# A change to a kernel

A Trainium2 kernel in Tile for eight cores. Each change is traced through the code before it is run; then its result is given, and at the end why.

## The reference

~~~python
import numpy as np
import jax
import jax.numpy as jnp
def _softmax(x, axis=-1):
    return jax.nn.softmax(x, axis=axis)
def _gelu(x):
    return jax.nn.gelu(x, approximate=True)
def _silu(x):
    return jax.nn.silu(x)
def _sigmoid(x):
    return jax.nn.sigmoid(x)
def _layernorm(x, axis=-1, eps=1e-05):
    m = jnp.mean(x, axis=axis, keepdims=True)
    v = jnp.var(x, axis=axis, keepdims=True)
    return (x - m) / jnp.sqrt(v + eps)
def _scatter_add(tgt, idx, src, axis=0):
    return tgt.at[idx].add(src)
def _segment_sum(src, seg, n):
    return jax.ops.segment_sum(src, seg, n)
kernel_name = 'mk_prb_d1_jaxref_r4_178328'
def setup_float32(seed: int=0):
    np.random.seed(seed)
    _w = jnp.asarray
    def _L0_attn_setup():
        import jax, jax.numpy as jnp
        import numpy as np
        B, T, C = (64, 64, 256)
        N_HEAD, HEAD_SIZE, KV_RANK = (16, 64, 128)
        BLOCK_SIZE = 64
        key = jax.random.key(0)
        ks = jax.random.split(key, 5)
        HD = N_HEAD * HEAD_SIZE
        def init(k, shape):
            fan_in = shape[0]
            bound = 1.0 / np.sqrt(fan_in)
            return jax.random.uniform(k, shape, jnp.float32, -bound, bound)
        return {'x': jax.random.normal(ks[0], (B, T, C), jnp.float32), 'w_kv_down': init(ks[1], (C, KV_RANK)), 'w_kv_up': init(ks[2], (KV_RANK, 2 * HD)), 'w_q': init(ks[3], (C, HD)), 'w_out': init(ks[4], (HD, C))}
    _L0_attn_in = _L0_attn_setup()
    def _L0_ffn_setup():
        import jax, jax.numpy as jnp
        import numpy as np
        H = 256
        I = 128
        E = 8
        K = 2
        SI = I * 2
        B, S = (2, 256)
        def _mlp(x, gw, uw, dw):
            return jax.nn.silu(x @ gw.T) * (x @ uw.T) @ dw.T
        key = jax.random.key(0)
        ks = jax.random.split(key, 9)
        s = 0.02
        return {'x': jax.random.normal(ks[0], (B, S, H), jnp.float32), 'gate_w': jax.random.normal(ks[1], (E, H), jnp.float32) * s, 'lb_bias': jnp.zeros((E,), jnp.float32), 'expert_gate_w': jax.random.normal(ks[2], (E, I, H), jnp.float32) * s, 'expert_up_w': jax.random.normal(ks[3], (E, I, H), jnp.float32) * s, 'expert_down_w': jax.random.normal(ks[4], (E, H, I), jnp.float32) * s, 'shared_gate_w': jax.random.normal(ks[5], (SI, H), jnp.float32) * s, 'shared_up_w': jax.random.normal(ks[6], (SI, H), jnp.float32) * s, 'shared_down_w': jax.random.normal(ks[7], (H, SI), jnp.float32) * s}
    _L0_ffn_in = _L0_ffn_setup()
    _d = {'L0_attn_x': _L0_attn_in['x'], 'L0_attn_w_kv_down': _L0_attn_in['w_kv_down'], 'L0_attn_w_kv_up': _L0_attn_in['w_kv_up'], 'L0_attn_w_q': _L0_attn_in['w_q'], 'L0_attn_w_out': _L0_attn_in['w_out'], 'L0_ffn_gate_w': _L0_ffn_in['gate_w'], 'L0_ffn_lb_bias': _L0_ffn_in['lb_bias'], 'L0_ffn_expert_gate_w': _L0_ffn_in['expert_gate_w'], 'L0_ffn_expert_up_w': _L0_ffn_in['expert_up_w'], 'L0_ffn_expert_down_w': _L0_ffn_in['expert_down_w'], 'L0_ffn_shared_gate_w': _L0_ffn_in['shared_gate_w'], 'L0_ffn_shared_up_w': _L0_ffn_in['shared_up_w'], 'L0_ffn_shared_down_w': _L0_ffn_in['shared_down_w']}
    _x0 = _d['L0_attn_x']
    _d['L0_attn_x'] = jax.random.normal(jax.random.fold_in(jax.random.key(0), 1), (8, 512, 256), dtype=_x0.dtype)
    del _x0
    return _d
def reference_float32(L0_attn_x, L0_attn_w_kv_down, L0_attn_w_kv_up, L0_attn_w_q, L0_attn_w_out, L0_ffn_gate_w, L0_ffn_lb_bias, L0_ffn_expert_gate_w, L0_ffn_expert_up_w, L0_ffn_expert_down_w, L0_ffn_shared_gate_w, L0_ffn_shared_up_w, L0_ffn_shared_down_w):
    def _L0_attn_ref(x, w_kv_down, w_kv_up, w_q, w_out):
        import jax, jax.numpy as jnp
        import numpy as np
        B, T, C = (64, 64, 256)
        N_HEAD, HEAD_SIZE, KV_RANK = (16, 64, 128)
        BLOCK_SIZE = 64
        Bx, Tx, Cx = x.shape
        HD = N_HEAD * HEAD_SIZE
        latent_kv = x @ w_kv_down
        kv = latent_kv @ w_kv_up
        k, v = (kv[..., :HD], kv[..., HD:])
        k = k.reshape(Bx, Tx, N_HEAD, HEAD_SIZE)
        v = v.reshape(Bx, Tx, N_HEAD, HEAD_SIZE)
        q = (x @ w_q).reshape(Bx, Tx, N_HEAD, HEAD_SIZE)
        scale = HEAD_SIZE ** (-0.5)
        att = jnp.einsum('bqhd,bkhd->bhqk', q, k) * scale
        causal = jnp.tril(jnp.ones((Tx, Tx), dtype=bool))
        att = jnp.where(causal, att, -jnp.inf)
        att = jax.nn.softmax(att, axis=-1)
        y = jnp.einsum('bhqk,bkhd->bqhd', att, v)
        y = y.reshape(Bx, Tx, HD)
        return y @ w_out
    def _L0_ffn_ref(x, gate_w, lb_bias, expert_gate_w, expert_up_w, expert_down_w, shared_gate_w, shared_up_w, shared_down_w):
        import jax, jax.numpy as jnp
        import numpy as np
        H = 256
        I = 128
        E = 8
        K = 2
        SI = I * 2
        B, S = (2, 256)
        def _mlp(x, gw, uw, dw):
            return jax.nn.silu(x @ gw.T) * (x @ uw.T) @ dw.T
        b, s, h = x.shape
        xf = x.reshape(-1, h)
        logits = xf @ gate_w.T + lb_bias
        scores = jax.nn.sigmoid(logits.astype(jnp.float32))
        topw, topi = jax.lax.top_k(scores, K)
        topw = (topw / (topw.sum(-1, keepdims=True) + 1e-08)).astype(x.dtype)
        out = jnp.zeros_like(xf)
        for e in range(E):
            m = topi == e
            sel = m.any(axis=-1)
            cnt = m.sum()
            wmean = (topw * m).sum() / jnp.maximum(cnt, 1).astype(topw.dtype)
            y = _mlp(xf, expert_gate_w[e], expert_up_w[e], expert_down_w[e])
            out = out + jnp.where(sel[:, None], y * wmean, jnp.zeros((), x.dtype))
        out = out.reshape(b, s, h)
        out = out + _mlp(x, shared_gate_w, shared_up_w, shared_down_w)
        return out
    x = L0_attn_x
    xn = _layernorm(x, axis=-1)
    x = x + _L0_attn_ref(xn, L0_attn_w_kv_down, L0_attn_w_kv_up, L0_attn_w_q, L0_attn_w_out) + _L0_ffn_ref(xn, L0_ffn_gate_w, L0_ffn_lb_bias, L0_ffn_expert_gate_w, L0_ffn_expert_up_w, L0_ffn_expert_down_w, L0_ffn_shared_gate_w, L0_ffn_shared_up_w, L0_ffn_shared_down_w)
    return x
_drawn_inputs = setup_float32
def setup_float32(seed=0):
    import zlib
    import numpy as np
    out = dict(_drawn_inputs(seed))
    spreads = {'L0_ffn_lb_bias': (0.0, 0.8)}
    factors = {'L0_attn_w_q': 32.606,
     'L0_ffn_gate_w': 7.838,
     'L0_ffn_expert_gate_w': 6.781,
     'L0_ffn_expert_up_w': 6.696,
     'L0_ffn_expert_down_w': 6.707,
     'L0_ffn_shared_gate_w': 3.38,
     'L0_ffn_shared_up_w': 3.345,
     'L0_ffn_shared_down_w': 3.349,
     'L0_attn_w_kv_down': 4.183,
     'L0_attn_w_kv_up': 3.732,
     'L0_attn_w_out': 3.748}
    for name, (base, spread) in spreads.items():
        noise = np.random.default_rng([zlib.crc32(name.encode()), seed]).standard_normal(out[name].shape)
        drawn = base * np.exp(spread * noise) if base else spread * noise
        out[name] = jnp.asarray(drawn.astype(out[name].dtype))
    for name, factor in factors.items():
        out[name] = (out[name] * factor).astype(out[name].dtype)
    return out
def setup_inputs():
    return {k: jnp.asarray(v).astype(jnp.bfloat16) for k, v in setup_float32(0).items()}
def reference(**inputs):
    out = reference_float32(**{k: v.astype(jnp.float32) for k, v in inputs.items()})
    return jax.tree.map(lambda v: v.astype(jnp.bfloat16), out)
~~~

## The kernel

This version passes the check below.

~~~python
import ml_dtypes
import numpy as np
import concourse.bass as bass
import concourse.tile as tile
from concourse import mybir
F32 = mybir.dt.float32
F16 = mybir.dt.float16
BF = mybir.dt.bfloat16
ALU = mybir.AluOpType
ACTF = mybir.ActivationFunctionType
AX = mybir.AxisListType
P = 128
NEG = -1.0e30
BIG = 60000.0
ORDER = (3, 1, 0, 2)
THIRDS = (0, 43, 86, 128)
ALL = [list(range(8))]
def _mask_factors():
    left = np.zeros((64, 2, 128), np.float32)
    right = np.zeros((64, 2, 64), np.float32)
    r = np.arange(64)
    right[:, :, :] = np.where(r[None, :] > r[:, None], NEG, 0.0)[:, None, :]
    left[r, 0, r] = 1.0
    left[r[:63], 1, 64 + r[:63]] = 1.0
    left[63, 1, 0:64] = 1.0
    right[63, 1, :] = NEG
    both = np.concatenate([left.reshape(64, -1), right.reshape(64, -1)], axis=1)
    return np.concatenate([both, both], axis=0).astype(ml_dtypes.bfloat16)
def _max_factors():
    left = np.zeros((64, 8, 3, 128), np.float16)
    for i in range(8):
        left[i, i] = 1.0
    for f in range(3):
        c0, c1 = THIRDS[f], THIRDS[f + 1]
        for k in range(c0 + 1, c1):
            left[8 + k - c0 - 1, :, f, k] = BIG
        left[8 + c1 - c0 - 1, :, f, c1:] = BIG
    return left.reshape(64, -1)
def _mask_columns():
    right = np.zeros((128, 2, 64), np.float16)
    for f in range(3):
        c0, c1 = THIRDS[f], THIRDS[f + 1]
        for q in range(c0, c1):
            for k in range(c0 + 1, c1):
                if k > q:
                    right[q, :, 8 + k - c0 - 1] = -BIG
            right[q, :, 8 + c1 - c0 - 1] = -BIG
    return right.reshape(128, 128)
def input_shard_spec():
    eight = ("core_a", "core_b", "hbm")
    return {
        "L0_attn_x": (eight, None, None),
        "L0_ffn_expert_gate_w": (eight, None, None),
        "L0_ffn_expert_up_w": (eight, None, None),
        "L0_ffn_expert_down_w": (eight, None, None),
        "L0_ffn_shared_gate_w": (eight, None),
        "L0_ffn_shared_up_w": (eight, None),
        "L0_ffn_shared_down_w": (eight, None),
    }
def kernel(tc: tile.TileContext, ins: dict, outs: list) -> None:
    with tc.manual_schedule(engines={mybir.EngineType.PE}):
        _body(tc, ins, outs)
def _body(tc, ins, outs):
    nc = tc.nc
    out = outs[0]
    x_d = ins["L0_attn_x"]
    with (
        tc.sbuf_pool(name="const", bufs=1) as cp,
        tc.sbuf_pool(name="work", bufs=2) as wp,
        tc.psum_pool(name="pu", bufs=4) as pu,
    ):
        x_sb = cp.tile([P, 4, 256], BF, name="x_sb")
        xr = x_d[0].rearrange("(t p) c -> p t c", p=P)
        wd = cp.tile([P, 2, 128], BF, name="wd")
        gw = cp.tile([8, 256], BF, name="gw")
        wgu = cp.tile([P, 2, 256], BF, name="wgu")
        wdn = cp.tile([P, 2, 128], BF, name="wdn")
        wsh = cp.tile([32, 3, 256], BF, name="wsh")
        wq = cp.tile([P, 2, 1024], BF, name="wq")
        wup = cp.tile([P, 2048], BF, name="wup")
        lb = cp.tile([P, 8], BF, name="lb")
        cst = cp.tile([P, 2 * 192], BF, name="cst")
        sm = cp.tile([P, 8, 3, P], F16, name="sm")
        wo = cp.tile([P, 8, 256], BF, name="wo")
        nc.vector.memset(lb[:], 0.0)
        nc.sync.dma_start(out=x_sb[:, 0:2], in_=xr[:, 0:2])
        nc.sync.dma_start(out=x_sb[:, 2:4], in_=xr[:, 2:4])
        for k, nm in enumerate(("gate", "up", "down")):
            nc.sync.dma_start(out=wsh[:, k], in_=ins[f"L0_ffn_shared_{nm}_w"][:, :])
        nc.sync.dma_start(out=wd[:], in_=ins["L0_attn_w_kv_down"].rearrange("(k p) r -> p k r", p=P))
        nc.gpsimd.dma_start(out=gw[:], in_=ins["L0_ffn_gate_w"][:, :])
        wqr = ins["L0_attn_w_q"].rearrange("(k p) r -> p k r", p=P)
        nc.sync.dma_start(out=wq[:, :, 0:512], in_=wqr[:, :, 0:512])
        nc.sync.dma_start(out=wup[:, 0:1024], in_=ins["L0_attn_w_kv_up"][:, 0:1024])
        nc.sync.dma_start(out=lb[0:1, :], in_=ins["L0_ffn_lb_bias"].rearrange("(o e) -> o e", o=1))
        nc.sync.dma_start(out=wup[:, 1024:2048], in_=ins["L0_attn_w_kv_up"][:, 1024:2048])
        nc.sync.dma_start(out=wq[:, :, 512:1024], in_=wqr[:, :, 512:1024])
        minus1 = cp.tile([P, 8], F32, name="minus1")
        nc.gpsimd.memset(minus1[:], -1.0)
        warm = cp.tile([P, 512], BF, name="warm")
        nc.vector.memset(warm[:], 0.0)
        idb = cp.tile([P, P], BF, name="idb")
        id16 = cp.tile([P, P], F16, name="id16")
        for t in (idb, id16):
            nc.gpsimd.memset(t[:], 0.0)
            nc.gpsimd.affine_select(out=t[:], in_=t[:], compare_op=ALU.not_equal, fill=1.0, base=0,
                                    pattern=[[-1, P]], channel_multiplier=1)
        m_l = cst[:, 0:256].rearrange("p (f c) -> p f c", f=2)
        m_r = cst[:, 256:384].rearrange("p (f c) -> p f c", f=2)
        eps = cp.tile([P, 1], F32, name="eps")
        nc.vector.memset(eps[:], 1e-5)
        sdum = cp.tile([P, 1], F32, name="sdum")
        nc.scalar.activation(out=sdum[:], in_=eps[:], func=ACTF.Sqrt)
        nc.scalar.dma_start(out=wgu[:, 0], in_=ins["L0_ffn_expert_gate_w"][0])
        nc.scalar.dma_start(out=wgu[:, 1], in_=ins["L0_ffn_expert_up_w"][0])
        nc.scalar.dma_start(out=wdn[:], in_=ins["L0_ffn_expert_down_w"][0].rearrange("(b h) i -> h b i", b=2))
        onesm = cp.tile([P, P], F16, name="onesm")
        nc.vector.memset(onesm[:], 1.0)
        mneg = []
        for k in range(4):
            mneg.append(cp.tile([P, P], F16, name=f"mneg{k}"))
        def warmup(n):
            pwm = pu.tile([P, 2, 512], F32, name="pwm", tag="u")
            for _ in range(n):
                nc.tensor.matmul(pwm[:, 0, :], warm[:, 0:P], warm[:], start=True, stop=True)
        warmup(8)
        warmup(1)
        gwT = cp.tile([P, 2, 8], BF, name="gwT")
        pg = pu.tile([P, 2, 8], BF, name="pg", tag="u")
        for c in range(2):
            nc.tensor.transpose(pg[:, c, :], gw[:, c * P:(c + 1) * P], idb[0:8, 0:8])
        nc.vector.tensor_copy(out=gwT[:], in_=pg[:])
        xnT = cp.tile([P, 2, 512], F16, name="xnT")
        mv = cp.tile([P, 4, 2], F32, name="mv")
        rstd = cp.tile([P, 4, 1], F32, name="rstd")
        xn = cp.tile([P, 4, 256], F16, name="xn")
        for hf in range(2):
            ts = slice(hf * 2, hf * 2 + 2)
            for t in (hf * 2, hf * 2 + 1):
                st = wp.tile([P, 6], F32, name="st", bufs=4)
                nc.vector.bn_stats(out=st[:], in_=x_sb[:, t, :])
                nc.vector.bn_aggr(out=mv[:, t, :], in_=st[:])
            std = wp.tile([P, 2, 1], F32, name="std")
            nc.scalar.activation(out=std[:], in_=mv[:, ts, 1:2], func=ACTF.Sqrt, bias=eps[:])
            nc.vector.reciprocal(out=rstd[:, ts], in_=std[:])
        for hf in range(2):
            pxt = pu.tile([P, 2, 256], F16, name="pxt", tag="u")
            for tt in range(2):
                t = hf * 2 + tt
                nc.vector.tensor_scalar(xn[:, t, :], x_sb[:, t, :], mv[:, t, 0:1], rstd[:, t, 0:1],
                                        ALU.subtract, ALU.mult)
                for c in range(2):
                    nc.tensor.transpose(pxt[:, c, tt * P:(tt + 1) * P], xn[:, t, c * P:(c + 1) * P], id16[:])
            if hf == 0:
                nc.scalar.copy(out=xnT[:, :, 0:256], in_=pxt[:])
            else:
                nc.vector.tensor_copy(out=xnT[:, :, 256:512], in_=pxt[:])
        nc.scalar.activation(out=sdum[:], in_=xnT[:, 0, 255:256], func=ACTF.Exp, scale=0.0)
        row0 = cp.tile([P, P], BF, name="row0")
        nc.vector.memset(row0[:], 0.0)
        nc.vector.memset(row0[0:1, :], 1.0)
        tri = cp.tile([P, 8, 8], F32, name="tri")
        nc.gpsimd.memset(tri[:], 0.0)
        nc.gpsimd.affine_select(out=tri[:], in_=tri[:], compare_op=ALU.is_ge, fill=1.0, base=0,
                                pattern=[[-1, 8], [1, 8]], channel_multiplier=0)
        selb = cp.tile([P, 4, 8], BF, name="selb")
        sel64 = cp.tile([P, 8, P], F16, name="sel64")
        nc.gpsimd.memset(sel64[:], 0.0)
        for b in (0, 64):
            v = sel64[b:b + 64]
            nc.gpsimd.affine_select(out=v, in_=v, compare_op=ALU.not_equal, fill=1.0, base=0,
                                    pattern=[[-1, 8], [0, P]], channel_multiplier=1)
        vaug = cp.tile([P, 4, 16, 65], F16, name="vaug")
        nc.vector.memset(vaug[:, :, :, 64:65], 1.0)
        wall = cp.tile([P, 8, 960], BF, name="wall")
        wshT = cp.tile([P, 4, 256], BF, name="wshT")
        def own_weights():
            pwt = pu.tile([P, 960], BF, name="pwt", tag="u")
            for k in range(2):
                for c in range(2):
                    o = k * 256 + c * P
                    nc.tensor.transpose(pwt[:, o:o + P], wgu[:, k, c * P:(c + 1) * P], idb[:])
            for b in range(2):
                nc.tensor.transpose(pwt[:, 512 + b * P:512 + (b + 1) * P], wdn[:, b, :], idb[:])
            for k in range(3):
                for c in range(2):
                    o = 768 + k * 64 + c * 32
                    nc.tensor.transpose(pwt[:, o:o + 32], wsh[:, k, c * P:(c + 1) * P], idb[0:32, 0:32])
            wown = cp.tile([P, 960], BF, name="wown")
            nc.vector.tensor_copy(out=wown[:], in_=pwt[:])
            with tc.collective(replica_groups=ALL, shared_outs=[wall[:]], sems=1) as cc:
                (rs,) = cc.sems
                inc = cc.remote_dma_broadcast_einops(wall[:], wown[:], remote_sem=rs, repeat="R p f -> S p R f")
                cc.wait_inc(rs, inc, acquire=[wall[:]])
            mcol = nc.inline_tensor(_mask_columns(), name="mask_columns")
            mxf = nc.inline_tensor(_max_factors(), name="max_factors")
            for first in (cst[0:1, 0:1], wo[0:1, 0, 0:1], sm[0:1, 0, 0, 0:1], sm[64:65, 0, 0, 0:1],
                          *(m[0:1, 0:1] for m in mneg)):
                nc.vector.tensor_copy(out=first, in_=wown[0:1, 0:1])
            nc.sync.dma_start(out=cst[:], in_=nc.inline_tensor(_mask_factors(), name="mask_factors")[:, :])
            for k in range(4):
                nc.sync.dma_start(out=mneg[k][:], in_=mcol[:, :])
            for b in (0, 64):
                nc.sync.dma_start(out=sm[b:b + 64].rearrange("p i f k -> p (i f k)"), in_=mxf[:, :])
            nc.sync.dma_start(out=wo[:], in_=ins["L0_attn_w_out"].rearrange("(k p) c -> p k c", p=P))
            for j in range(4):
                nc.gpsimd.tensor_copy(out=wshT[:, j].rearrange("p (r i) -> p r i", r=8),
                                      in_=wall[:, :, 768 + j * 32:768 + (j + 1) * 32])
        own_weights()
        latT = cp.tile([P, 512], F16, name="latT")
        pl = pu.tile([P, 512], F32, name="pl", tag="u")
        for c in range(2):
            nc.tensor.matmul(pl[:], wd[:, c, :], xnT[:, c, :], start=(c == 0), stop=(c == 1))
        nc.vector.tensor_copy(out=latT[:], in_=pl[:])
        qT = cp.tile([P, 8, 512], F16, name="qT")
        kT = cp.tile([P, 8, 512], F16, name="kT")
        def q_unit(i2):
            pq = pu.tile([P, 2, 512], F32, name="pq", tag="u")
            for j in range(2):
                i = i2 * 2 + j
                for c in range(2):
                    nc.tensor.matmul(pq[:, j, :], wq[:, c, i * P:(i + 1) * P], xnT[:, c, :],
                                     start=(c == 0), stop=(c == 1))
            nc.scalar.mul(out=qT[:, i2 * 2:i2 * 2 + 2, :], in_=pq[:], mul=0.125)
        def k_unit(i2):
            pk = pu.tile([P, 2, 512], F32, name="pk", tag="u")
            for j in range(2):
                i = i2 * 2 + j
                nc.tensor.matmul(pk[:, j, :], wup[:, i * P:(i + 1) * P], latT[:], start=True, stop=True)
            if i2 == 3:
                nc.scalar.copy(out=kT[:, i2 * 2:i2 * 2 + 2, :], in_=pk[:])
            else:
                nc.vector.tensor_copy(out=kT[:, i2 * 2:i2 * 2 + 2, :], in_=pk[:])
        def v_unit(t):
            pv = pu.tile([P, 16, 64], F32, name="pv", tag="u")
            for j in range(2):
                nc.tensor.matmul(pv[:, j * 8:(j + 1) * 8, :], latT[:, t * P:(t + 1) * P],
                                 wup[:, 1024 + j * 512:1024 + (j + 1) * 512], start=True, stop=True)
            if t >= 2:
                nc.vector.tensor_copy(out=vaug[:, t, :, 0:64], in_=pv[:])
            else:
                nc.scalar.copy(out=vaug[:, t, :, 0:64], in_=pv[:])
        sc = cp.tile([P, 4, 8], F32, name="sc")
        def logits():
            plg = pu.tile([P, 4, 8], F32, name="plg", tag="u")
            for t in range(4):
                for c in range(2):
                    nc.tensor.matmul(plg[:, t, :], xnT[:, c, t * P:(t + 1) * P], gwT[:, c, :],
                                     start=(t == 0 and c == 0), stop=False, skip_group_check=True)
                nc.tensor.matmul(plg[:, t, :], row0[:], lb[:], start=False, stop=True, skip_group_check=True)
            nc.scalar.activation(out=sc[:], in_=plg[:], func=ACTF.Exp, scale=-1.0)
        def router_a():
            nc.vector.tensor_scalar(sc[:], sc[:], 1.0, None, ALU.add)
            nc.vector.reciprocal(out=sc[:], in_=sc[:])
            sj = sc[:, :, None, :].to_broadcast([P, 4, 8, 8])
            si = sc[:, :, :, None].to_broadcast([P, 4, 8, 8])
            gt = cp.tile([P, 4, 8, 8], F32, name="gt")
            eq = cp.tile([P, 4, 8, 8], F32, name="eq")
            for t in range(4):
                nc.vector.tensor_tensor(eq[:, t], sj[:, t], si[:, t], ALU.is_equal)
                nc.gpsimd.tensor_tensor(eq[:, t], eq[:, t], tri[:], ALU.mult)
                nc.vector.tensor_tensor(gt[:, t], sj[:, t], si[:, t], ALU.is_gt)
            nc.vector.tensor_tensor(gt[:], gt[:], eq[:], ALU.add)
            rank = cp.tile([P, 4, 8], F32, name="rank")
            nc.vector.tensor_reduce(out=rank[:], in_=gt[:], axis=AX.X, op=ALU.add)
            stat = cp.tile([P, 4, 16], F16, name="stat")
            sel = stat[:, :, 8:16]
            nc.vector.tensor_scalar(sel, rank[:], 2.0, None, ALU.is_lt)
            nc.vector.tensor_copy(out=selb[:], in_=sel)
            ws = cp.tile([P, 4, 8], F32, name="ws")
            nc.vector.tensor_tensor(ws[:], sc[:], sel, ALU.mult)
            tsum = cp.tile([P, 4], F32, name="tsum")
            nc.vector.tensor_reduce(out=tsum[:], in_=ws[:], axis=AX.X, op=ALU.add)
            nc.vector.tensor_scalar(tsum[:], tsum[:], 1e-8, None, ALU.add)
            nc.vector.reciprocal(out=tsum[:], in_=tsum[:])
            nc.vector.tensor_tensor(stat[:, :, 0:8], ws[:], tsum[:, :, None].to_broadcast([P, 4, 8]), ALU.mult)
            return stat
        sall = cp.tile([P, 8, 16], F32, name="sall")
        msk = cp.tile([P, 8, 512], BF, name="msk")
        wm = cp.tile([P, 8], F32, name="wm")
        dws = cp.tile([P, 8, 256], BF, name="dws")
        def router_b(stat):
            pst = pu.tile([8, 512], BF, name="pst", tag="u")
            for t in range(4):
                nc.tensor.transpose(pst[:, t * P:(t + 1) * P], selb[:, t, :], idb[:])
            selT = cp.tile([8, 512], BF, name="selT")
            nc.vector.tensor_copy(out=selT[:], in_=pst[:])
            sel_d = nc.dram_tensor("sel_rows", (8, 512), BF, kind="Internal")
            nc.sync.dma_start(out=sel_d[:, :], in_=selT[:])
            nc.sync.dma_start(out=msk[:].rearrange("p e t -> p (e t)"),
                              in_=sel_d[:, :].rearrange("e t -> (e t)").partition_broadcast(P))
            psn = pu.tile([P, 16], F32, name="psn", tag="u")
            for t in range(4):
                nc.tensor.matmul(psn[:], onesm[:], stat[:, t, :], start=(t == 0), stop=(t == 3))
            smine = cp.tile([P, 16], F32, name="smine")
            nc.vector.tensor_copy(out=smine[:], in_=psn[:])
            with tc.collective(replica_groups=ALL, shared_outs=[sall[:]], sems=1) as cc:
                (rs,) = cc.sems
                inc = cc.remote_dma_broadcast_einops(sall[:], smine[:], remote_sem=rs, repeat="R p f -> S p R f")
                cc.wait_inc(rs, inc, acquire=[sall[:]])
        def wmean():
            half = sall[:]
            for n in (4, 2, 1):
                part = cp.tile([P, n, 16], F32, name=f"part{n}")
                nc.gpsimd.tensor_tensor(part[:], half[:, 0:n], half[:, n:2 * n], ALU.add)
                half = part[:]
            cnt = cp.tile([P, 8], F32, name="cnt")
            nc.gpsimd.tensor_scalar(cnt[:], half[:, 0, 8:16], 1.0, 1.0, ALU.max, ALU.mult)
            nc.gpsimd.tensor_tensor(cnt[:], cnt[:], minus1[:], ALU.pow)
            nc.gpsimd.tensor_tensor(wm[:], half[:, 0, 0:8], cnt[:], ALU.mult)
        hT = cp.tile([P, 10, 512], BF, name="hT")
        def ffn_w(e, k, c):
            if e < 8:
                return wall[:, e, k * 256 + c * P:k * 256 + (c + 1) * P]
            b = e - 8
            return wshT[:, k * 2 + c, b * P:(b + 1) * P]
        def ffn_unit(e):
            pf = pu.tile([P, 2, 512], F32, name="pf", tag="u")
            for c in range(2):
                nc.tensor.matmul(pf[:, 0, :], ffn_w(e, 0, c), xnT[:, c, :], start=(c == 0), stop=(c == 1))
            for c in range(2):
                nc.tensor.matmul(pf[:, 1, :], ffn_w(e, 1, c), xnT[:, c, :], start=(c == 0), stop=(c == 1))
            u = wp.tile([P, 512], BF, name="u", bufs=4)
            g = wp.tile([P, 512], BF, name="g", bufs=4)
            if e in ffn_order[-2:]:
                th = wp.tile([P, 512], F32, name="th", bufs=2)
                nc.scalar.activation(out=th[:], in_=pf[:, 0, :], func=ACTF.Tanh, scale=0.5)
                nc.scalar.mul(out=u[:], in_=pf[:, 1, :], mul=0.5)
                nc.vector.scalar_tensor_tensor(out=g[:], in0=th[:], scalar=1.0, in1=pf[:, 0, :],
                                               op0=ALU.add, op1=ALU.mult)
            else:
                nc.scalar.activation(out=g[:], in_=pf[:, 0, :], func=ACTF.Silu)
                nc.scalar.copy(out=u[:], in_=pf[:, 1, :])
                if e == ffn_order[-3]:
                    nc.scalar.activation(out=sdum[:], in_=u[:, 0:1], func=ACTF.Exp, scale=0.0)
            if e >= 8:
                nc.gpsimd.tensor_tensor(hT[:, e, :], g[:], u[:], ALU.mult)
            else:
                hr = wp.tile([P, 512], BF, name="hr", bufs=8)
                eng = nc.vector if e in ffn_order[6:8] else nc.gpsimd
                eng.tensor_tensor(hr[:], g[:], u[:], ALU.mult)
                hrs[e] = hr
        ffn_order = [0, 1, 8, 9, 2, 3, 4, 5, 6, 7]
        hrs = {}
        def mask_h(es):
            for e in es:
                nc.gpsimd.tensor_tensor(hT[:, e, :], hrs[e][:], msk[:, e, :], ALU.mult)
        def scale_down():
            for e in range(8):
                nc.gpsimd.tensor_scalar(dws[:, e, :], wall[:, e, 512:768], wm[:, e:e + 1], 1.0, ALU.mult, ALU.mult)
        iters = []
        for qb in ORDER:
            npu = (4, 2, 1, 1)[qb]
            per = 2 if qb >= 2 else 4
            for p0 in range(0, 8, per):
                iters.append((qb, p0, per, [(p, npu) for p in range(p0, p0 + per, npu)]))
        def s_unit(t, pr0, npu):
            qb = iters[t][0]
            N = (qb + 1) * P
            ps = pu.tile([P, 2, 512], F32, name="ps", tag="u")
            for j in range(npu):
                i = pr0 + j
                for par in range(2):
                    b = par * 64
                    nc.tensor.matmul(ps[:, par, j * N:(j + 1) * N], qT[b:b + 64, i, qb * P:(qb + 1) * P],
                                     kT[b:b + 64, i, 0:N], start=(j == 0), stop=False, skip_group_check=True)
            for j in range(npu):
                for f in range(2):
                    c0 = (j + 1) * N - P + f * 64
                    for par in range(2):
                        b = par * 64
                        nc.tensor.matmul(ps[:, par, c0:c0 + 64], m_l[b:b + 64, f, :], m_r[b:b + 64, f, :],
                                         start=False, stop=True, skip_group_check=True)
            nc.vector.tensor_reduce(
                out=mneg[t // 2 % 4][:].rearrange("p (a i) -> p a i", a=2)[:, :, pr0:pr0 + npu],
                in_=ps[:, :, 0:npu * N].rearrange("p a (j n) -> p a j n", j=npu),
                axis=AX.X, op=ALU.max, negate=True)
        mTs = {}
        yns = {}
        yTs = {}
        pts = {}
        def turn(a, b, k, eng=None):
            w0, w1 = (1 if a is None else 0), (3 if b is not None else 1)
            pp = pu.tile([P, 2, 512], F32, name="pp", tag="u")
            if w0 == w1:
                return pp, lambda: None
            ptr = pp[:, 0, :].rearrange("p (k q) -> p k q", q=P)
            if a is not None:
                nc.tensor.matmul(ptr[:, 0, :], mneg[a // 2 % 4][:], id16[:], start=True, stop=True)
            if b is not None:
                ynf = yns[b][k][:].rearrange("p h d -> p (h d)")
                for j in range(2):
                    nc.tensor.matmul(ptr[:, 1 + j, :], ynf[:, j * P:(j + 1) * P], id16[:], start=True, stop=True)
            def evacuate():
                both = wp.tile([P, 3, P], F16, name="both", bufs=14)
                if eng is None:
                    nc.scalar.copy(out=both[:, w0:w1], in_=ptr[:, w0:w1])
                else:
                    eng.tensor_copy(out=both[:, w0:w1], in_=ptr[:, w0:w1])
                if a is not None:
                    mTs[a] = mTs[a + 1] = both[:, 0]
                if b is not None:
                    qb, p0 = iters[b][:2]
                    for j in range(2):
                        yTs[qb, p0 + 2 * k + j] = both[:, 1 + j]
            return pp, evacuate
        def st_unit(t, pr0, npu):
            qb = iters[t][0]
            N = (qb + 1) * P
            mT = mTs[t]
            ps = pu.tile([P, 2, 512], F32, name="pst2", tag="u")
            for j in range(npu):
                i = pr0 + j
                if qb:
                    for par in range(2):
                        b = par * 64
                        nc.tensor.matmul(ps[:, par, j * N:j * N + qb * P].rearrange("p (k q) -> p k q", k=qb),
                                         sel64[b:b + 64, i, :],
                                         mT[b:b + 64, None, :].to_broadcast([64, qb, P]),
                                         start=(j == 0), stop=False, skip_group_check=True)
                for f in range(3):
                    c0, c1 = THIRDS[f], THIRDS[f + 1]
                    o = j * N + qb * P
                    for par in range(2):
                        b = par * 64
                        nc.tensor.matmul(ps[:, par, o + c0:o + c1], sm[b:b + 64, i, f, :], mT[b:b + 64, c0:c1],
                                         start=(qb == 0 and j == 0 and f == 0), stop=False, skip_group_check=True)
                for kb in range(qb + 1):
                    for par in range(2):
                        b = par * 64
                        nc.tensor.matmul(ps[:, par, j * N + kb * P:j * N + (kb + 1) * P],
                                         kT[b:b + 64, i, kb * P:(kb + 1) * P],
                                         qT[b:b + 64, i, qb * P:(qb + 1) * P],
                                         start=False, stop=True, skip_group_check=True)
            pt = wp.tile([P, 2, npu, N], F16, name=f"pt{qb}", bufs=6)
            nc.scalar.activation(out=pt[:], in_=ps[:, :, 0:npu * N].rearrange("p a (j n) -> p a j n", j=npu),
                                 func=ACTF.Exp)
            for j in range(npu):
                pts[qb, pr0 + j] = pt[:, :, j, :]
        def pv_group(t, k, pp):
            qb, p0 = iters[t][:2]
            n = qb + 1
            py = pp[:, 1, 0:260].rearrange("p (h d) -> p h d", h=4)
            first = True
            for hh in range(4):
                i = p0 + 2 * k + hh // 2
                for kb in range(n):
                    nc.tensor.matmul(py[:, hh, :], pts[qb, i][:, hh % 2, kb * P:(kb + 1) * P],
                                     vaug[:, kb, 2 * i + hh % 2, :],
                                     start=first, stop=(kb == n - 1), skip_group_check=True)
                    first = False
            def divide():
                rc = wp.tile([P, 4, 1], F32, name="rc")
                nc.vector.reciprocal(out=rc[:], in_=py[:, :, 64:65])
                yn = wp.tile([P, 4, 64], F16, name="yn", bufs=8)
                nc.vector.tensor_tensor(yn[:], py[:, :, 0:64], rc[:].to_broadcast([P, 4, 64]), ALU.mult)
                yns.setdefault(t, []).append(yn)
            return divide
        pos = {}
        def down(qb, es=range(10)):
            if 0 in es:
                pos[qb] = pu.tile([P, 256], F32, name="po", tag="u")
            po = pos[qb]
            for e in es:
                if e < 8:
                    dw = dws[:, e, :]
                    o = po[:]
                else:
                    dw = wall[:, :, 768 + 128 + (e - 8) * 32:768 + 128 + (e - 7) * 32]
                    o = po[:].rearrange("p (r h) -> p r h", r=8)
                nc.tensor.matmul(o, hT[:, e, qb * P:(qb + 1) * P], dw, start=(e == 0), stop=False)
            if qb == ORDER[-1] and 0 in es:
                nc.tensor.matmul(po[:], idb[:], x_sb[:, qb, :], start=False, stop=False)
        def project(qb, i):
            nc.tensor.matmul(pos[qb][:], yTs[qb, i], wo[:, i, :], start=False, stop=(i == 7))
        def store(qb):
            po = pos[qb]
            res = wp.tile([P, 256], BF, name="res", bufs=4)
            if qb == ORDER[-1]:
                nc.scalar.copy(out=res[:], in_=po[:])
            else:
                nc.vector.tensor_tensor(res[:], po[:], x_sb[:, qb, :], ALU.add)
            every = wp.tile([P, 8, 256], BF, name="every", bufs=4)
            cuts = [(0, 128)] if qb != ORDER[-1] else [(0, 64), (64, 128)]
            with tc.collective(replica_groups=ALL, shared_outs=[every[:]], sems=len(cuts)) as cc:
                incs = [cc.remote_dma_broadcast_einops(every[a:b], res[a:b], remote_sem=cc.sems[k],
                                                       repeat="R p f -> S p R f")
                        for k, (a, b) in enumerate(cuts)]
                for k, (a, b) in enumerate(cuts):
                    cc.wait_inc(cc.sems[k], incs[k], acquire=[every[a:b]])
            for k, (a, b) in enumerate(cuts):
                eng = (nc.sync, nc.scalar)[k]
                eng.dma_start(out=out[:, qb * P + a:qb * P + b, :].rearrange("r p c -> p r c"), in_=every[a:b])
        q_unit(0)
        logits()
        q_unit(1)
        k_unit(0)
        stat = router_a()
        v_unit(0)
        k_unit(1)
        q_unit(2)
        v_unit(1)
        k_unit(2)
        q_unit(3)
        v_unit(2)
        k_unit(3)
        v_unit(3)
        s_at = {0: 0, 2: 1, 5: 2, 8: 3}
        turn_at = {5: 0}
        turn_in = {0: 2, 2: 4, 4: 6, 6: 8, 7: 10}
        ffn_in = {0: 7}
        for r in range(10 - len(ffn_in)):
            if r in s_at:
                for pr0, npu in iters[s_at[r]][3]:
                    s_unit(s_at[r], pr0, npu)
            ffn_unit(ffn_order[r])
            if r == 3:
                router_b(stat)
            if r in turn_at:
                turn(turn_at[r], None, 0)[1]()
            if r == 4:
                wmean()
            if r == 6:
                scale_down()
        mask_h(e for e in range(8) if e not in ffn_in.values())
        last = len(iters)
        tail = last - 2
        s_plan = {0: (4,), 1: (5,), 2: (6, 7), 3: (8,), 4: (9,), 5: (10,), 6: (11,)}
        def narrow(t):
            a = [lambda p=p: st_unit(t, *p) for p in iters[t][3]]
            b = [lambda s=s, p=p: s_unit(s, *p) for s in s_plan.get(t, ()) for p in iters[s][3]]
            if t == 0:
                a, b = b, a
            while a or b:
                if a:
                    a.pop(0)()
                if b:
                    b.pop(0)()
        def closes(t):
            qb, p0, per = iters[t][:3]
            return qb if qb != ORDER[-1] and p0 + per == 8 else None
        def finish(t):
            qb = closes(t)
            if qb is not None:
                for i in range(8):
                    project(qb, i)
                store(qb)
        def wide(t):
            nxt = turn_in.get(t)
            prev = t - 3 if t >= 3 else None
            np_ = iters[prev][2] // 2 if prev is not None else 0
            nv = iters[t - 1][2] // 2 if t else 0
            if prev is not None and closes(prev) is not None:
                down(closes(prev))
            for k in range(max(np_, nv, 1)):
                pp, evacuate = turn(nxt if k == 0 else None, prev if k < np_ else None, k,
                                    nc.vector if t >= 8 else None)
                if k < nv:
                    divide = pv_group(t - 1, k, pp)
                evacuate()
                if k < nv:
                    divide()
            if t in ffn_in:
                ffn_unit(ffn_in[t])
                mask_h([ffn_in[t]])
            if prev is not None:
                finish(prev)
        def pv_only(t):
            for k in range(iters[t][2] // 2):
                pp = pu.tile([P, 2, 512], F32, name="pv", tag="u")
                pv_group(t, k, pp)()
        def turn_only(t, eng):
            for k in range(iters[t][2] // 2):
                turn(None, t, k, eng)[1]()
        for t in range(0, tail, 2):
            narrow(t)
            narrow(t + 1)
            wide(t)
            wide(t + 1)
        qb = ORDER[-1]
        if closes(tail - 3) is not None:
            down(closes(tail - 3))
        turn_only(tail - 3, None)
        finish(tail - 3)
        narrow(tail)
        narrow(tail + 1)
        pp, evacuate = turn(None, tail - 2, 0, nc.vector)
        divide = pv_group(tail - 1, 0, pp)
        evacuate()
        divide()
        down(qb, range(3))
        pv_only(tail)
        down(qb, range(3, 6))
        pv_only(tail + 1)
        down(qb, range(6, 8))
        def project_all(t):
            for i in range(iters[t][1], iters[t][1] + iters[t][2]):
                project(qb, i)
        turn_only(tail - 1, None)
        turn_only(tail, None)
        down(qb, range(8, 10))
        project_all(tail - 2)
        turn_only(tail + 1, None)
        project_all(tail - 1)
        project_all(tail)
        project_all(tail + 1)
        store(qb)
~~~

## The check

Each version is built for the chip and then run in the instruction-level simulator with its race detector on. The run must end, and the outputs must be finite and agree with the reference within bounds. A version can fail by a data race, a semaphore race, a deadlock, NaN or inf, wrong values, a read of memory that it has not written, or a refusal by the build. The simulator fills memory that was never written with NaN and refuses most reads of bytes that still belong to an earlier tile. Tile gives a tile its slot at its first write; tiles of one tag take their slots in the order in which the code first writes them, while other ready work may be reordered; a deadlock over slots is found when the kernel is built. The race detector takes semaphore waits and drains, with what follows from them, as order. Queue order serves between TensorE's matmuls and transposes, except in the row-tile case below; on another engine it does not order a compute instruction's write after an earlier compute instruction's read, whatever the distance. It also counts as data races, when nothing orders them, two engines on one PSUM bank and 32-partition quadrant, reads included; two matmuls from different row tiles of one tiling mode into one bank and quadrant; and two Pool instructions in which different Q7 cores both read or both write the same 16 partitions, the cores being counted from each operand's start partition. A wait on an engine's compute instruction covers its earlier compute instructions. Most reads of SBUF or PSUM bytes last written under another tensor's name are refused, padding included.

## Change 1, to the kernel above

~~~diff
--- before.py
+++ after.py
@@ -505,10 +505,10 @@
         v_unit(2)
         k_unit(3)
         v_unit(3)
-        s_at = {0: 0, 2: 1, 5: 2, 8: 3}
+        s_at = {0: 0, 2: 1, 5: 2, 7: 3}
         turn_at = {5: 0}
         turn_in = {0: 2, 2: 4, 4: 6, 6: 8, 7: 10}
-        ffn_in = {0: 7}
+        ffn_in = {0: 6, 1: 7}
         for r in range(10 - len(ffn_in)):
             if r in s_at:
                 for pr0, npu in iters[s_at[r]][3]:
~~~

### Trace

1. Hunks. One hunk, two altered lines. `s_at` has iteration 3's score pass at r = 7 instead of r = 8: it touches `mneg[1]` and PSUM tag "u". `ffn_in` goes from `{0: 7}` to `{0: 6, 1: 7}`: it alters the trip count `range(10 - len(ffn_in))`, the filter on `mask_h`, and the `ffn_unit`/`mask_h` calls inside `wide(0)` and `wide(1)`. Touched: `pf` in tag "u", `u`, `g`, `th`, `hr`, `hT`.

2. Does the shorter loop drop work? The range is now `range(8)`, r = 0..7. `ffn_order` is [0, 1, 8, 9, 2, 3, 4, 5, 6, 7], so the loop runs units 0, 1, 8, 9, 2, 3, 4, 5. Units 6 and 7 remain, and `ffn_in` names exactly these. `s_at` keys 0, 2, 5, 7 are all reached; a key of 8 would have been skipped, and it was moved. `router_b` (r = 3), `wmean` (4), `turn_at` (5) and `scale_down` (6) all still run.

3. Is `mneg[1]` complete before it is transposed? Iterations: qb 3 gives 0–3 (per 2), qb 1 gives 4–5, qb 0 gives 6–7, qb 2 gives 8–11. Iterations 2 and 3 use `mneg[t // 2 % 4]` = `mneg[1]`, pairs 4, 5 and 6, 7. Pass 2 runs at r = 5, pass 3 at r = 7. The reader is `turn_in` 0 → 2 in `wide(0)`, after the loop in code order, and Tile tracks the RAW on the tile. `turn(0)` at r = 5 reads `mneg[0]`, filled at r = 0 and 2. Neither read comes early.

4. Are all eight experts masked, once each, after their `hrs` entry exists? The generator `e for e in range(8) if e not in ffn_in.values()` now yields 0..5; all six have an `hrs` entry from the loop. `wide(0)` calls `ffn_unit(6)`, then `mask_h([6])`; `wide(1)` calls `ffn_unit(7)`, then `mask_h([7])`. `wide(1)` is reached, since the driver calls `wide(t + 1)` with t = 0. No KeyError.

5. Does any `down` read `hT[:, 6]` or `hT[:, 7]` before it is written? `wide(t)` calls `down(closes(t - 3))`. `closes(3)` is the first non-None (qb 3, p0 6 + per 2 = 8), so the first is in `wide(6)`. Both writes come in `wide(0)` and `wide(1)`, far ahead in code, so no NaN enters.

6. Does a unit change its formula? `ffn_order[-2:]` is [6, 7], `ffn_order[-3]` is 5, `ffn_order[6:8]` is [4, 5]; all depend on position in `ffn_order`, which is unaltered. Unit 6 used the Tanh form before and still does: (tanh(x/2) + 1)·x times up/2 equals silu(x)·up. Its `scalar_tensor_tensor` takes `th` from SBUF and one input from PSUM, within the one-PSUM-input limit the Trainium skill (PSUM) gives for VectorE. Unit 5's dummy Exp still precedes it.

7. Can slots lock? Tag "u" has 4 slots. In `wide(0)`, `turn(2, None, 0)` writes `pp`, and since nv = 0 it is only evacuated; then `pf` for unit 6 is written. In `wide(1)`, nxt and prev are None, so `turn` returns an unwritten `pp` and `pv_group(0, 0, pp)` makes its first write; `evacuate` is a no-op and `divide` frees it. Then `pf` for unit 7 is written, with readers Tanh, mul and the vector op. No `po` is held yet.

8. SBUF rotation next. `hr` has 8 buffers for 8 experts, so none is reused. `u` and `g` (4 buffers) are freed by the product into `hr` or `hT` and, for unit 5's `u`, the dummy Exp as well, which wait on nothing from later PE work. `th` has 2 buffers for units 6 and 7. Could Pool's masks of 0..5 block the product of 6? They wait on `msk`, whose DMA chain starts from `selb` and the r = 3 transposes, all earlier on PE. No cycle.

9. Pool pairs: the products and masks cover partitions 0–127 from start 0, so core k keeps its own 16 partitions; differing cores never meet. PSUM sharing: `pf` takes its own two-bank slot and the vector and scalar reads of it are ordered by Tile per bank. The moved `s_unit(3)` writes its own `ps` slot with the same row-tile banks (par 0 and 1 in separate banks).

10. Weighing: nothing is left out, no index runs past, shapes and space are unchanged. The riskiest new access is the late write of `hT[:, 6, :]` and `hT[:, 7, :]` against `down`; it is closed by `prev = t - 3` with `closes(3)`, which puts the first read in `wide(6)`. The forecast is a pass.

Verdict before the run: it passes the check (chance of passing: 95 in 100).

### Result

The version passed the check.

## Why change 1 passed

A near version produced NaN or inf:

~~~text
concourse.bass_interp.WorkerFailure: Worker process crashed during simulation: 7 (exit code 1)
Worker 7 raised bass_rust.NonfiniteError: dt.float32@pst2_843_set:[[1024, 128], [1, 1024]]_acted has 20802 nonfinite elements, 15.87066650390625%
~~~

From that version to this one:

~~~diff
--- before.py
+++ after.py
@@ -506,5 +506,5 @@
         k_unit(3)
         v_unit(3)
-        s_at = {0: 0, 2: 1, 5: 2, 8: 3}
+        s_at = {0: 0, 2: 1, 5: 2, 7: 3}
         turn_at = {5: 0}
         turn_in = {0: 2, 2: 4, 4: 6, 6: 8, 7: 10}
~~~

The easiest break is the shortened trip count. With two entries in `ffn_in = {0: 6, 1: 7}`, `range(10 - len(ffn_in))` stops at r = 7, and a score pass keyed 8 in `s_at` would silently never run. `7: 3` keeps it inside the range, so `s_unit` still fills pairs 6 and 7 of `mneg[1]` before `turn(2, None, 0)` transposes it in `wide(0)`.

The near version kept `8: 3`. Pairs 6 and 7 of `mneg[1]` then hold only what `mcol` loaded: zeros in the eight maximum columns of each half, since `_mask_columns` sets entries from 8 upward. `st_unit` for iteration 3 therefore subtracts no row maximum, and Exp overflows. The message fits: `pst2_843_set` is the `pst2` PSUM tile, and 20802 of 131072 elements is the printed 15.87 percent. The message names no iteration, but the two versions differ only in whether iteration 3's score pass runs, and only `st_unit` for iteration 3 selects pairs 6 and 7 of `mneg[1]` before iteration 11's score pass fills them, so the tile is iteration 3's.

The deciding rule comes from the code: a side task keyed by a loop index runs only while the loop reaches that index.

The moved units are safe too: `wide(0)` and `wide(1)` write `hT` for experts 6 and 7, and `down` first reads it in `wide(6)`.

The trace in hindsight. Step 2 decided it: r runs 0 to 7, and "a key of 8 would have been skipped, and it was moved". Step 3 follows the same columns to their transposition. Step 10 ranks the late `hT` writes as the riskiest access, while the near run shows that the riskiest place was the `s_at` key; both were closed. The pass settles the slot and Pool doubts of steps 7 to 9 for the check; nothing here was run on a chip. No step rested on left-out lines.

To carry over. When a change shortens a loop whose side work is looked up by its index, check every key of each such table against the new range, and ask what the skipped work's buffer would hold instead.
